# A change to a kernel

A Trainium2 kernel in raw Bass. Each change is traced through the code before it is run; then its result is given, and at the end why.

## The inputs

From the reference program:

~~~python
kernel_name = 'mk_gnn_preln_d1_gnn_r8_49c34e'
_drawn_inputs = setup_inputs
def setup_inputs(seed: int=0):
    np.random.seed(seed)
    _w = jnp.asarray
    def _rec_inputs():
        import jax
        import jax.numpy as jnp
        _gk = jax.random.key(seed)
        x = -0.000202 + 1 * jax.random.normal(jax.random.fold_in(_gk, 1), (12500, 128), jnp.float32)
        _s = jax.random.randint(jax.random.fold_in(_gk, 2), (200000,), 0, 12500, jnp.int32)
        _d = jax.random.randint(jax.random.fold_in(_gk, 3), (200000,), 0, 12500, jnp.int32)
        _loop = jnp.arange(12500, dtype=jnp.int32)
        src = jnp.concatenate([_s, _d, _loop])
        dst = jnp.concatenate([_d, _s, _loop])
        _o = jnp.argsort(dst, stable=True)
        src = src[_o]
        dst = dst[_o]
        edge_attr_64 = 0.000155561 + 1.00019 * jax.random.normal(jax.random.fold_in(_gk, 11), (412500, 64), jnp.float32)
        return (x, src, dst, edge_attr_64)
    x, src, dst, edge_attr_64 = _rec_inputs()
    def _L0_gnn_setup():
        import jax, jax.numpy as jnp
        import numpy as np
        N_NODES, N_EDGES = (6250, 75000)
        NODE_DIM, EDGE_DIM = (128, 64)
        H, HD = (4, 32)
        key = jax.random.key(seed)
        k = jax.random.split(key, 6)
        node_features = jax.random.normal(k[0], (N_NODES, NODE_DIM), jnp.float32)
        edge_indices = jax.random.randint(k[1], (2, N_EDGES), 0, N_NODES, jnp.int32)
        edge_features = jax.random.normal(k[2], (N_EDGES, EDGE_DIM), jnp.float32)
        W_node = jax.random.normal(k[3], (H * HD, NODE_DIM), jnp.float32) / np.sqrt(NODE_DIM).astype(np.float32)
        W_edge = jax.random.normal(k[4], (H * HD, EDGE_DIM), jnp.float32) / np.sqrt(EDGE_DIM).astype(np.float32)
        a = jax.random.normal(k[5], (H, 3 * HD), jnp.float32)
        return {'node_features': node_features, 'edge_indices': edge_indices, 'edge_features': edge_features, 'W_node': W_node, 'W_edge': W_edge, 'a': a}
    _L0_gnn_all = _L0_gnn_setup()
    _L0_gnn_in = {k: v for k, v in _L0_gnn_all.items() if k in ('W_node', 'W_edge', 'a')}
    del _L0_gnn_all
    return {'x': x, 'src': src, 'dst': dst, 'edge_attr_64': edge_attr_64, 'L0_gnn_W_node': _L0_gnn_in['W_node'], 'L0_gnn_W_edge': _L0_gnn_in['W_edge'], 'L0_gnn_a': _L0_gnn_in['a']}
def setup_inputs(seed=0):
    import zlib
    import numpy as np
    out = dict(_drawn_inputs(seed))
    spreads = {}
    factors = {}
    for name, (base, spread) in spreads.items():
        noise = np.random.default_rng([zlib.crc32(name.encode()), seed]).standard_normal(out[name].shape)
        drawn = base * np.exp(spread * noise) if base else spread * noise
        out[name] = jnp.asarray(drawn.astype(out[name].dtype))
    for name, factor in factors.items():
        out[name] = (out[name] * factor).astype(out[name].dtype)
    return out
~~~

## The kernel

This version passes the check below. Parts that the changes do not touch are left out, as marked.

~~~python
import concourse.bass as bass
from concourse import mybir
from contextlib import ExitStack
P = 128
N = 12500
E = 412500
D = 128
H = 4
HD = 32
K = 64
W = 98
NP = P * W
T = 3224
KB = 13
BLOCKS = T // KB
PAIRS2 = BLOCKS // 2
SLOTS = 4
HB = HD + 1
VAL = H * HB
ROW = VAL + H
COL = KB + 1
CL = 512
CE = P * T // CL
SENTINEL = 16000
BIG = 2.0 ** 126
EPS = 1e-5
NG = 7
STEPS = W // NG
UN = 8
ITERS = BLOCKS // UN
RING = 8
PIECES = 8
PT = T // PIECES
def graph_attention_kernel(nc, x, x_t, src, dstf, dst16, lasts, ends, first, ea, w_node, w_node_t, a_blk, we2,
                           ident_c, centre_c, cols_c, out):
    fp32, bf16, i32, i16 = mybir.dt.float32, mybir.dt.bfloat16, mybir.dt.int32, mybir.dt.int16
    ALU = mybir.AluOpType
    ACT = mybir.ActivationFunctionType
    ds = bass.ds
    rows = nc.dram_tensor("rows_scratch", [NP, ROW], fp32).ap()
    tnode_d = nc.dram_tensor("tnode_scratch", [NP, H], fp32).ap()
    rest_d = nc.dram_tensor("rest_scratch", [NP, 1], fp32).ap()
    tdst_d = nc.dram_tensor("tdst_scratch", [P * T + NP, H], fp32).ap()
    state_d = nc.dram_tensor("state_scratch", [P * T + 1, ROW], fp32).ap()
    ctx = ExitStack()
    with ctx:
        def sb(name, shape, dt):
            return ctx.enter_context(nc.sbuf_tensor(name, shape, dt))
        def ps(name, cols):
            return ctx.enter_context(nc.psum_tensor(name, [P, cols], fp32))
        def sem(name):
            return ctx.enter_context(nc.semaphore(name))
        big = sb("big", [P, T * H], fp32)
        td = big[:, :].rearrange("p (t h) -> p t h", h=H)
        hT = big[:, 0:NP]
        xr = big[:, 0:NP].rearrange("p (w d) -> p w d", d=D)
        idx = sb("idx", [P, 2, SLOTS * KB], i32)
        slots = sb("slots", [P, SLOTS * KB, ROW], fp32)
        V = sb("V", [P, 2, ROW * COL], fp32)
        R = sb("R", [P, 2, KB, ROW], fp32)
        eab = sb("eab", [P, 2, KB * P], fp32)
        pen = sb("pen", [P, BLOCKS, H, COL], bf16)
        pen_a = sb("pen_a", [P, T], bf16)
        att = sb("att", [P, H * COL], fp32)
        z = sb("z", [P, H * KB], fp32)
        z2 = sb("z2", [P, H * KB], fp32)
        dm = sb("dm", [P, H * KB], fp32)
        D1 = sb("D1", [P, 2, H * KB], fp32)
        D2 = sb("D2", [P, 2, H * COL], fp32)
        w_att = sb("w_att", [P, 2 * H], fp32)
        w_ext = sb("w_ext", [P, D + 2 * H], fp32)
        w_raw = sb("w_raw", [P, D], fp32)
        we_raw = sb("we_raw", [P, 2 * K], fp32)
        a_sb = sb("a_sb", [P, 3 * H], fp32)
        ident = sb("ident", [P, P], fp32)
        centre = sb("centre", [P, P], fp32)
        cols = sb("cols", [P, W + 4], fp32)
        last_b = sb("last_b", [P, CL], fp32)
        half_n = sb("half_n", [P, W + 1], fp32)
        sgn = sb("sgn", [P, W + 1], fp32)
        chunk_i = sb("chunk_i", [P, W + 1], i32)
        within = sb("within", [P, W + 1], fp32)
        cnt = sb("cnt", [P, W + 1], fp32)
        deg = sb("deg", [P, W], fp32)
        none_f = sb("none_f", [P, W], fp32)
        pick = sb("pick", [P, W], fp32)
        put_i = sb("put_i", [P, W], i32)
        get_i = sb("get_i", [P, W], i32)
        rest = sb("rest", [P, W], fp32)
        tnode = sb("tnode", [P, W, H], fp32)
# ... lines 91 to 95 left out
        ends_s = sb("ends_s", [P, 4], fp32)
        first_i = sb("first_i", [P, 1], i32)
        t_first = sb("t_first", [P, H], fp32)
        x_first = sb("x_first", [P, D], fp32)
        rest_first = sb("rest_first", [P, 1], fp32)
        s_first = sb("s_first", [P, ROW], fp32)
        flag = sb("flag", [P, 8], fp32)
        fe_i = sb("fe_i", [P, 1], i32)
        fix_i = sb("fix_i", [P, 1], i32)
        assert UN % (2 * SLOTS) == 0 and BLOCKS % UN == 0 and T % PIECES == 0
        slot_flat = slots[:, :, :].rearrange("p a b -> p (a b)")
        sq = [slot_flat[:, k * NG * P:(k + 1) * NG * P] for k in range(2)]
        row_t = [slot_flat[:, 2 * NG * P + k * NG * ROW:2 * NG * P + (k + 1) * NG * ROW].rearrange("p (w r) -> p w r", r=ROW)
# ... lines 109 to 113 left out
        junk = pen[:, :, :, :].rearrange("p a b c -> p (a b c)")
        junk_a = [junk[:, k * CL:(k + 1) * CL] for k in range(9)]
        junk_v = [junk[:, 9 * CL + k * CE:9 * CL + (k + 1) * CE] for k in range(RING)]
        junk_w = V[:, 1, :].bitcast(bf16)[:, 0:T]
        A = ps("A", 2048)
# ... lines 119 to 123 left out
        var_p = [ps_x[:, 0:W // 2], ps_w[:, 0:W // 2]]
        centred = [A[:, k * 1024:k * 1024 + NG * P] for k in range(2)]
        WE = D + 2 * H
        proj = [(0, 3, ps_ae[0]), (3, 6, ps_ae[1]), (6, 7, ps_w)]
        loaded_x = [sem(f"loaded_x{k}") for k in range(STEPS)]
        loaded_w, loaded_ends, loaded_dst, loaded_lasts = (
            sem("loaded_w"), sem("loaded_ends"), sem("loaded_dst"), sem("loaded_lasts"))
        filled, tdst_filled, zeroed, zero_stored = sem("filled"), sem("tdst_filled"), sem("zeroed"), sem("zero_stored")
        half_done, w_done, w_copied, consts = sem("half_done"), sem("w_done"), sem("w_copied"), sem("consts")
        centre_done, squared, var_done, var_copied, rstd_done, projected, rows_ready = (
            sem("centre_done"), sem("squared"), sem("var_done"), sem("var_copied"), sem("rstd_done"),
            sem("projected"), sem("rows_ready"))
        rows_stored = [sem(f"rows_stored{k}") for k in range(2)]
        chunk_ready, chunk_dma, chunk_used = sem("chunk_ready"), [sem(f"chunk_dma{k}") for k in range(RING)], sem("chunk_used")
        put_ready, tnode_stored, scattered, rest_ready, rest_stored = (
            sem("put_ready"), sem("tnode_stored"), sem("scattered"), sem("rest_ready"), sem("rest_stored"))
        pen_a_done, pen_set, pen_done, first_dma, flags_done = (
            sem("pen_a_done"), sem("pen_set"), sem("pen_done"), sem("first_dma"), sem("flags_done"))
        td_dma = [sem(f"td_dma{k}") for k in range(PIECES)]
        idx_dma = [sem(f"idx_dma{k}") for k in range(2)]
        ea_dma = [sem(f"ea_dma{k}") for k in range(2)]
        gather_dma = [sem(f"gather_dma{k}") for k in range(SLOTS)]
        store_dma = [sem(f"store_dma{k}") for k in range(2)]
        ae_done, logits_done, d_ready, w_ready, a_ready, val_done, scanned, copied = (
            sem("ae_done"), sem("logits_done"), sem("d_ready"), sem("w_ready"), sem("a_ready"), sem("val_done"),
            sem("scanned"), sem("copied"))
        end_packed, end_t, mf_done, fac_done, sf_done, end_back, fix_gather, fix_max, fix_exp, fix_ready, fix_dma = (
            sem("end_packed"), sem("end_t"), sem("mf_done"), sem("fac_done"), sem("sf_done"), sem("end_back"),
            sem("fix_gather"), sem("fix_max"), sem("fix_exp"), sem("fix_ready"), sem("fix_dma"))
        get_dma = [sem(f"get_dma{k}") for k in range(STEPS)]
        slots_taken = sem("slots_taken")
        em_done, group_done, stored = sem("em_done"), sem("group_done"), sem("stored")
        x_again = [sem(f"x_again{k}") for k in range(STEPS // 2)]
        block = ctx.enter_context(nc.Block())
        def after(eng, s, v):
            if not (isinstance(v, int) and v <= 0):
                eng.wait_ge(s, v)
        def loop(eng, body):
            for q in range(UN):
                body(0, q)
            with eng.Fori(1, ITERS) as it:
                for q in range(UN):
                    body(it, q)
        EB = ITERS * UN
        hk = lambda a: a.rearrange("p (h t) -> p h t", h=H)
        vcols = lambda k: V[:, k, :].rearrange("p (c t) -> p c t", t=COL)
        mcols = lambda k: V[:, k, VAL * COL:ROW * COL]
        def tail_views():
            f = {}
            o = 0
            def take(n, parts=P):
                nonlocal o
                a = v_tail[0:parts, o:o + n]
                o += n
                return a
            f["pk"], f["pm"] = take(VAL), take(VAL)
            f["pw"], f["mk"] = take(P), take(P)
            f["mf"], f["e1"], f["e2"], f["sf"] = take(P + 1), take(P), take(P), take(P + 1)
            f["nm"] = take(P)
            assert o <= ROW * COL
            r0 = R[:, 0, :, :].rearrange("p a b -> p (a b)")
            q = 0
            def more(n, parts=P):
                nonlocal q
                a = r0[0:parts, q:q + n]
                q += n
                return a
# ... lines 191 to 196 left out
            f["dg"] = more(NG * H)
            assert q <= KB * ROW
            return f
        @block.sync
        def _(sp):
            sp.dma_start(last_b[:, :], lasts.broadcast_to([P, CL])).then_inc(loaded_lasts, 16)
            sp.dma_start(cols[:, :], cols_c).then_inc(loaded_lasts, 16)
            for a, b in ((w_raw, w_node), (we_raw, we2), (a_sb, a_blk), (centre, centre_c), (ident, ident_c)):
                sp.dma_start(a[:, :], b).then_inc(loaded_w, 16)
            sp.dma_start(w_ext[:, 0:D], w_node_t).then_inc(loaded_w, 16)
            for g in range(STEPS):
                sp.dma_start(hT[:, g * NG * P:(g + 1) * NG * P], x_t[:, g * NG * P:(g + 1) * NG * P]).then_inc(loaded_x[g], 16)
            sp.dma_start(dst_s, dstf).then_inc(loaded_dst, 16)
            sp.dma_start(ends_s[:, :], ends).then_inc(loaded_ends, 16)
            sp.dma_start(first_i[:, :], first).then_inc(loaded_ends, 16)
            sp.wait_ge(zeroed, 1)
            sp.dma_start(state_d[P * T:P * T + 1, :], zero_row[:, :]).then_inc(zero_stored, 16)
            sp.wait_ge(filled, 1)
            td_rows = tdst_d[0:P * T, :].rearrange("(p t) h -> p (t h)", p=P)
            for k in range(H):
                sp.dma_start(td_rows[:, k * T:(k + 1) * T], fill).then_inc(tdst_filled, 16)
            sp.dma_start(idx[:, 0, :], src[:, 0:SLOTS * KB]).then_inc(idx_dma[0], 16)
            for g in range(STEPS):
                sp.wait_ge(rows_ready, g + 1)
                sp.dma_start(rows.rearrange("(p w) r -> p w r", p=P)[:, g * NG:(g + 1) * NG, :], row_t[g % 2]).then_inc(rows_stored[g % 2], 16)
                if g == 6:
                    sp.wait_ge(tdst_filled, 64)
                    for d in range(2):
                        sp.dma_start(eab[:, d, :], ea[d * P:(d + 1) * P, :]).then_inc(ea_dma[d], 16)
            sp.dma_start(tnode_d.rearrange("(p w) h -> p (w h)", p=P), tnode[:, :, :].rearrange("p w h -> p (w h)")).then_inc(tnode_stored, 16)
            sp.wait_ge(rest_ready, 1)
            sp.dma_start(rest_d.rearrange("(p w) a -> p (w a)", p=P), rest[:, :]).then_inc(rest_stored, 16)
            sp.wait_ge(scattered, 16 * W)
            for k in range(PIECES):
                a, b = k * PT * H, (k + 1) * PT * H
                sp.dma_start(big[:, a:b], td_rows[:, a:b]).then_inc(td_dma[k], 16)
            state_rows = state_d[0:P * T, :].rearrange("(p t) r -> p (t r)", p=P)
            def store(b, k):
                sp.wait_ge(copied, b + 1)
                sp.dma_start(state_rows[:, ds(b * (KB * ROW), KB * ROW)], R[:, k, :, :].rearrange("p t r -> p (t r)")).then_inc(store_dma[k], 16)
            def body(it, q):
                i = it * UN + q
                if q % SLOTS == 0:
                    j = it * 2 + q // SLOTS
                    after(sp, gather_dma[SLOTS - 1], j * (16 * KB))
                    sp.dma_start(idx[:, 1 - q // SLOTS, :], src[:, ds(j * (SLOTS * KB) + SLOTS * KB, SLOTS * KB)]).then_inc(idx_dma[1 - q // SLOTS], 16)
                if q % 2 == 0:
                    d = it * (UN // 2) + q // 2
                    sp.wait_ge(ae_done, d + 1)
                    sp.dma_start(eab[:, q // 2 % 2, :], ea[ds(d * P + 2 * P, P), :]).then_inc(ea_dma[q // 2 % 2], 16)
                if not (isinstance(i, int) and i == 0):
                    store(i - 1, 1 - q % 2)
            loop(sp, body)
            store(EB - 1, 1)
            sp.wait_ge(d_ready, EB)
            for m in range(STEPS // 2):
                a, b = m * 2 * NG, (m + 1) * 2 * NG
                sp.dma_start(xr[:, a:b, :], x.rearrange("(p w) d -> p w d", p=P)[:, a:b, :]).then_inc(x_again[m], 16)
            o = out[0:NP, :].rearrange("(p w) d -> p w d", p=P)
            for g in range(STEPS):
                sp.wait_ge(group_done, g + 1)
                sp.dma_start(o[:, g * NG:(g + 1) * NG, :], xr[:, g * NG:(g + 1) * NG, :]).then_inc(stored, 16)
            sp.wait_ge(stored, 16 * STEPS)
            sp.wait_ge(fix_dma, 16)
        @block.gpsimd
        def _(pool):
            def gather(buf, table, index, done):
                pool.indirect_dma_start(buf, None, table, bass.IndirectOffsetOnAxis(ap=index, axis=0)).then_inc(done, 16)
            def scatter(table, index, buf, done):
                pool.indirect_dma_start(table, bass.IndirectOffsetOnAxis(ap=index, axis=0), buf, None).then_inc(done, 16)
            nc.gpsimd.memset(minus_half[:, :], -0.5)
            pool.drain()
            pool.wait_ge(loaded_lasts, 32)
            nc.gpsimd.tensor_tensor(half_n[:, :], cols[:, 0:W + 1], minus_half[:, 0:1].broadcast_to([P, W + 1]), ALU.add).then_inc(half_done, 1)
            def rstd_of(part):
                a, b = part * W // 2, (part + 1) * W // 2
                pool.wait_ge(var_copied, part + 1)
                nc.gpsimd.tensor_tensor(rstd[:, a:b], var_s[:, a:b], minus_half[:, a:b], ALU.pow).then_inc(rstd_done, 1)
            for k in range(W + 1):
                if k % 9 == 0:
                    pool.wait_ge(chunk_ready, k // 9 + 1)
                if k >= RING:
                    pool.wait_ge(chunk_used, k - RING + 1)
                gather(ring[:, k % RING, :], dst16[:, :], chunk_i[:, k:k + 1], chunk_dma[k % RING])
            rstd_of(0)
            rstd_of(1)
            pool.wait_ge(tdst_filled, 64)
            pool.wait_ge(put_ready, 1)
            for g in range(STEPS):
                pool.wait_ge(rows_ready, g + 1)
                for n in range(NG):
                    k = g * NG + n
                    scatter(tdst_d[:, :], put_i[:, k:k + 1], tnode[:, k, :], scattered)
            pool.wait_ge(loaded_ends, 32)
            pool.wait_ge(tnode_stored, 16)
            gather(t_first[:, :], tnode_d[:, :], first_i[:, 0:1], first_dma)
            for k in range(2):
                pool.wait_ge(rows_stored[k], 16 * (STEPS // 2))
            def body(it, q):
                s = q % SLOTS
                if s == 0:
                    pool.wait_ge(idx_dma[q // SLOTS], it * 16 + 16)
                after(pool, val_done, it * UN + q - SLOTS + 1)
                pool.sem_inc(slots_taken, 1)
                for j in range(KB):
                    gather(slots[:, s * KB + j, :], rows[:, :], idx[:, q // SLOTS, s * KB + j:s * KB + j + 1], gather_dma[s])
            loop(pool, body)
            pool.wait_ge(rest_stored, 16)
            gather(x_first[:, :], x[:, :], first_i[:, 0:1], first_dma)
            gather(rest_first[:, :], rest_d[:, :], first_i[:, 0:1], first_dma)
            pool.wait_ge(flags_done, 1)
            pool.wait_ge(zero_stored, 16)
            for k in range(2):
                pool.wait_ge(store_dma[k], 16 * (BLOCKS // 2))
            pool.wait_ge(val_done, BLOCKS)
            gather(s_first[:, :], state_d[:, :], fe_i[:, 0:1], fix_gather)
            for g in range(STEPS):
                if g >= 7:
                    pool.wait_ge(group_done, g - 6)
                for n in range(NG):
                    k = g * NG + n
                    gather(slots[:, k % 49, :], state_d[:, :], get_i[:, k:k + 1], get_dma[g])
            pool.wait_ge(fix_ready, 1)
            pool.wait_ge(stored, 16 * STEPS)
            scatter(out[:, :], fix_i[:, 0:1], x_first[:, :], fix_dma)
        @block.scalar
        def _(act):
            act.wait_ge(half_done, 1)
            act.wait_ge(loaded_lasts, 32)
            def count_chunks(m):
                for k in range(9 * m, 9 * m + 9):
                    nc.scalar.activation(junk_a[k % 9], last_b[:, :], ACT.Sign, bias=half_n[:, k:k + 1], scale=-1.0, accum_out=sgn[:, k:k + 1])
                act.drain()
                nc.scalar.activation(chunk_i[:, 9 * m:9 * m + 9], sgn[:, 9 * m:9 * m + 9], ACT.Copy, bias=CL / 2.0, scale=0.5).then_inc(chunk_ready, 1)
            def copy_weights():
                act.wait_ge(w_done, 1)
                act.wait_ge(consts, 1)
                nc.scalar.copy(w_ext[:, D:D + 2 * H], ps_x[:, 128:128 + 2 * H])
                nc.scalar.copy(w_att[0:K, 0:H], ps_x[0:K, 256:256 + H])
                nc.scalar.copy(w_att[K:2 * K, H:2 * H], ps_x[K:2 * K, 256:256 + H]).then_inc(w_copied, 1)
            def node_step(g):
                act.wait_ge(centre_done, g + 1)
                after(act, var_done, g - 1)
                nc.scalar.activation(sq[g % 2], centred[g % 2], ACT.Square)
                nc.scalar.activation(hT[:, g * NG * P:(g + 1) * NG * P], centred[g % 2], ACT.Relu).then_inc(squared, 1)
            count_chunks(0)
            copy_weights()
            for g in range(STEPS):
                node_step(g)
                if g < 10:
                    count_chunks(g + 1)
            act.wait_ge(pen_a_done, 1)
            act.wait_ge(pen_set, 1)
            for h in range(H):
                last = nc.scalar.activation(pen[:, :, h, 1:COL], pen_a[:, :].rearrange("p (b t) -> p b t", t=KB), ACT.Relu)
            last.then_inc(pen_done, 1)
            def body(it, q):
                i = it * UN + q
                v = q % 2
                act.wait_ge(d_ready, i + 1)
                after(act, val_done, i - 1)
                nc.scalar.activation(w_exp[v], D1[:, v, :], ACT.Exp).then_inc(w_ready, 1)
                after(act, scanned, i)
                nc.scalar.activation(a_all.rearrange("p (h v t) -> p h v t", h=H, v=HB),
                                     D2[:, v, :].rearrange("p (h a t) -> p h a t", h=H, a=1).broadcast_to([P, H, HB, COL]),
                                     ACT.Exp).then_inc(a_ready, 1)
                if not (isinstance(i, int) and i == 0):
                    copy_state(i - 1, 1 - v, it, q)
            def copy_state(b, k, it, q):
                if isinstance(b, int):
                    after(act, store_dma[k], 16 * (b // 2))
                else:
                    after(act, store_dma[k], it * (8 * UN) + 16 * ((q - 1) // 2))
                nc.scalar.copy(R[:, k, :, :], vcols(k)[:, :, 1:COL].rearrange("p c t -> p t c")).then_inc(copied, 1)
            loop(act, body)
            act.wait_ge(scanned, EB)
            copy_state(EB - 1, 1, 0, 0)
            act.wait_ge(mf_done, 1)
            f = tail_views()
            nc.scalar.activation(f["e1"], f["e1"], ACT.Exp)
            nc.scalar.activation(f["e2"], f["e2"], ACT.Exp)
            nc.scalar.activation(f["g1"], f["g1"], ACT.Exp)
            nc.scalar.activation(f["g2"], f["g2"], ACT.Exp).then_inc(fac_done, 1)
            act.wait_ge(fix_max, 1)
            nc.scalar.activation(f["fx"], f["fx"], ACT.Exp).then_inc(fix_exp, 1)
            for g in range(STEPS):
                act.wait_ge(get_dma[g], 16 * NG)
                after(act, group_done, g - 1)
                k = g * NG % 49
                nc.scalar.activation(f["em"][g % 2], slots[:, k:k + NG, VAL:ROW], ACT.Exp, scale=-1.0).then_inc(em_done, 1)
        @block.vector
        def _(dve):
            nc.vector.memset(fill, -BIG)
            nc.vector.memset(zero_row[:, :], 0.0)
            nc.vector.memset(ones[:, :], 1.0)
            nc.vector.memset(w_att[:, :], 0.0)
            nc.vector.memset(D2[:, :, :], -BIG)
# ... lines 394 to 396 left out
            dve.drain().then_inc(filled, 1)
            dve.sem_inc(zeroed, 1)
            dve.sem_inc(consts, 1)
            def count_within(k):
                dve.wait_ge(chunk_dma[k % RING], 16 * (k // RING + 1))
                nc.vector.tensor_scalar(junk_v[k % RING], ring[:, k % RING, :], cols[:, k:k + 1], None, ALU.is_lt, ALU.add,
                                        accum_out=within[:, k:k + 1]).then_inc(chunk_used, 1)
            def variance(part):
                a, b = part * W // 2, (part + 1) * W // 2
                dve.wait_ge(var_done, 7 * (part + 1))
                nc.vector.tensor_scalar(var_s[:, a:b], var_p[part], 1.0 / D, EPS, ALU.mult, ALU.add).then_inc(var_copied, 1)
            def project_copy(g):
                dve.wait_ge(projected, g + 1)
                dve.wait_ge(rstd_done, 1 if g < 7 else 2)
                after(dve, rows_stored[g % 2], 16 * (g // 2))
                for a, b, bank in proj:
                    v = bank[:, 0:(b - a) * WE].rearrange("p (w r) -> p w r", r=WE)
# ... lines 414 to 455 left out
            nc.vector.scalar_tensor_tensor(get_i[:, :], cnt[:, 1:W + 1], -1.0, pick[:, :], ALU.add, ALU.add)
            for g in range(STEPS):
                project_copy(g)
            nc.vector.memset(pen[:, :, :, 0:1], -BIG).then_inc(pen_set, 1)
# ... lines 460 to 469 left out
            nc.vector.tensor_scalar(flag[:, 5:6], flag[:, 5:6], -1.0, 1.0, ALU.mult, ALU.add)
            nc.vector.tensor_tensor(flag[:, 7:8], ends_s[:, 1:2], cols[:, W + 2:W + 3], ALU.subtract)
            dve.drain()
            nc.vector.tensor_tensor(flag[:, 6:7], flag[:, 0:1], flag[:, 5:6], ALU.mult)
            dve.drain()
            nc.vector.tensor_tensor(flag[:, 7:8], flag[:, 7:8], flag[:, 6:7], ALU.mult)
            dve.drain()
            nc.vector.tensor_tensor(fix_i[:, :], flag[:, 7:8], cols[:, W + 2:W + 3], ALU.add).then_inc(flags_done, 1)
            def targets(k):
                dve.wait_ge(td_dma[k], 16)
                a, b = k * PT, (k + 1) * PT
                if k == 0:
                    dve.wait_ge(first_dma, 16)
                    nc.vector.tensor_copy(td[:, 0, :], t_first[:, :])
                    dve.drain()
                for h in range(H):
                    nc.vector.tensor_tensor_scan(td[:, a:b, h], pen_a[:, a:b], td[:, a:b, h],
                                                 td[:, a - 1, h:h + 1] if k else -BIG, ALU.min, ALU.max)
            def logits(it, q):
                i = it * UN + q
                v = q % 2
                s = q % SLOTS
                dve.wait_ge(gather_dma[s], it * (32 * KB) + 16 * KB * (q // SLOTS + 1))
                nc.vector.tensor_tensor(hk(z[:, :]), slots[:, s * KB:(s + 1) * KB, VAL:ROW].rearrange("p t h -> p h t"),
                                        td[:, ds(i * KB, KB), :].rearrange("p t h -> p h t"), ALU.add)
                dve.drain()
                if v == 0:
                    dve.wait_ge(ae_done, it * (UN // 2) + q // 2 + 1)
                nc.vector.tensor_tensor(hk(z2[:, :]), hk(z[:, :]),
                                        ps_ae[q // 2 % 2][:, v * H * KB:(v + 1) * H * KB].rearrange("p (t h) -> p h t", h=H),
                                        ALU.add).then_inc(logits_done, 1)
                dve.drain()
                nc.vector.scalar_tensor_tensor(hk(att[:, :])[:, :, 1:COL], hk(z2[:, :]), 0.2, hk(z2[:, :]), ALU.mult, ALU.max)
                dve.drain()
                after(dve, copied, i - 1)
                nc.vector.tensor_tensor_scan(mcols(v), pen[:, ds(i, 1), :, :].rearrange("p a h t -> p (a h t)"), att[:, :], 0.0, ALU.min, ALU.max)
                dve.drain()
                after(dve, a_ready, i - 1)
                nc.vector.tensor_tensor(hk(D1[:, v, :]), hk(att[:, :])[:, :, 1:COL], hk(mcols(v))[:, :, 1:COL], ALU.subtract)
                nc.vector.tensor_tensor(hk(dm[:, :]), hk(mcols(v))[:, :, 0:KB], hk(mcols(v))[:, :, 1:COL], ALU.subtract)
                nc.vector.tensor_copy(hk(att[:, :])[:, :, 0:1], hk(mcols(v))[:, :, KB:COL])
                dve.drain()
                nc.vector.scalar_tensor_tensor(hk(D2[:, v, :])[:, :, 1:COL], pen[:, ds(i, 1), :, 1:COL].rearrange("p a h t -> p (a h) t"),
                                               -BIG, hk(dm[:, :]), ALU.add, ALU.add)
                dve.drain().then_inc(d_ready, 1)
            def sums(b, k, s, fresh):
                dve.wait_ge(w_ready, b + 1)
                v4 = vcols(k)[:, 0:VAL, :].rearrange("p (h v) t -> p h v t", h=H)
                nc.vector.tensor_tensor(v4[:, :, :, 1:COL],
                                        slots[:, s * KB:(s + 1) * KB, 0:VAL].rearrange("p t (h v) -> p h v t", h=H),
                                        w_exp[k].rearrange("p (h a t) -> p h a t", h=H, a=1).broadcast_to([P, H, HB, KB]),
                                        ALU.mult).then_inc(val_done, 1)
                if fresh:
                    nc.vector.memset(vcols(k)[:, 0:VAL, 0:1], 0.0)
                else:
                    nc.vector.tensor_copy(vcols(k)[:, 0:VAL, 0:1], vcols(1 - k)[:, 0:VAL, KB:COL])
                dve.drain()
# ... lines 527 to 530 left out
            dve.drain()
            def body(it, q):
                first_block = isinstance(it, int) and q == 0
                logits(it, q)
                if isinstance(it, int) and q < PIECES - 1:
                    targets(q + 1)
                if not first_block:
                    sums(it * UN + q - 1, 1 - q % 2, (q - 1) % SLOTS, isinstance(it, int) and q == 1)
            loop(dve, body)
            dve.drain()
            sums(EB - 1, 1, SLOTS - 1, False)
            dve.drain()
            f = tail_views()
# ... lines 544 to 551 left out
            nc.vector.tensor_copy(f["pw"], flag[:, 3:4].broadcast_to([P, P]))
            dve.wait_ge(store_dma[0], 16 * (BLOCKS // 2))
            nc.vector.memset(f["mf"], 0.0)
            nc.vector.memset(f["mf4"], 0.0)
# ... lines 556 to 612 left out
            dg = f["dg"].rearrange("p (w h) -> p w h", h=H)
            for g in range(STEPS):
                k = g * NG % 49
                rows_g = slots[:, k:k + NG, 0:VAL].rearrange("p w (h v) -> p w h v", h=H)
                dve.wait_ge(em_done, g + 1)
                nc.vector.tensor_tensor(dg, f["em"][g % 2], rest[:, g * NG:(g + 1) * NG].rearrange("p (w b) -> p w b", b=1).broadcast_to([P, NG, H]), ALU.mult)
# ... lines 619 to 632 left out
        def _(pe):
# ... lines 634 to 638 left out
            def centring(g):
                pe.wait_ge(loaded_x[g], 16)
                after(pe, squared, g - 1)
                for a, b in ((0, 512), (512, NG * P)):
                    last = mm(centred[g % 2][:, a:b], centre[:, :], hT[:, g * NG * P + a:g * NG * P + b], start=True, stop=True)
                last.then_inc(centre_done, 1)
            centring(0)
            pe.wait_ge(w_copied, 1)
            for g in range(STEPS):
                if g + 1 < STEPS:
                    centring(g + 1)
                pe.wait_ge(squared, g + 1)
# ... lines 651 to 653 left out
            pe.wait_ge(var_copied, 2)
            for g in range(STEPS):
                after(pe, rows_ready, g)
                for a, b, bank in proj:
                    for n in range(a, b):
                        last = mm(bank[:, (n - a) * WE:(n - a + 1) * WE], hT[:, (g * NG + n) * P:(g * NG + n + 1) * P], w_ext[:, :],
                                  start=True, stop=True)
                last.then_inc(projected, 1)
            pe.wait_ge(rows_ready, STEPS)
            def body(it, q):
                if q % 2 == 0:
                    k = q // 2 % 2
                    pe.wait_ge(ea_dma[k], it * 32 + 16 * (q // 4 + 1))
                    after(pe, logits_done, it * UN + q - 2)
                    for n in range(KB):
                        last = mm(ps_ae[k][:, n * 2 * H:(n + 1) * 2 * H], eab[:, k, n * P:(n + 1) * P], w_att[:, :], start=True, stop=True)
                    last.then_inc(ae_done, 1)
# ... lines 671 to 682 left out
def kernel(**inputs):
    import numpy as _np
    import concourse.bacc as _bacc
    from concourse import mybir as _mybir
    from concourse.bass_utils import run_bass_kernel_spmd as _run
    x = _np.asarray(inputs["x"])
    src = _np.asarray(inputs["src"])
    dst = _np.asarray(inputs["dst"])
    ea = _np.asarray(inputs["edge_attr_64"])
    w_node = _np.asarray(inputs["L0_gnn_W_node"])
    w_edge = _np.asarray(inputs["L0_gnn_W_edge"])
    att = _np.asarray(inputs["L0_gnn_a"])
    f4 = _np.float32
    xp = _np.zeros((NP, D), f4)
    xp[:N] = x
    xt = xp.reshape(P, W, D).transpose(2, 1, 0).reshape(D, NP)
    srcp = _np.zeros(P * T, _np.int32)
    srcp[:E] = src
    dstp = _np.full(P * T, SENTINEL, _np.int32)
    dstp[:E] = dst
    dst2 = dstp.reshape(P, T)
    dst512 = dstp.reshape(CL, CE)
    ends = _np.full((P, 4), -1.0, f4)
    ends[1:, 0] = dst2[:-1, -1]
    ends[:, 1] = dst2[:, 0]
    ends[:, 2] = dst2[:, -1]
    ends[:-1, 3] = dst2[1:, 0]
    eap = _np.zeros((P * T, K), f4)
    eap[:E] = ea
    eat = eap.reshape(P, PAIRS2, KB, 2, K).transpose(1, 3, 4, 2, 0).reshape(PAIRS2 * P, KB * P)
    eat = _np.concatenate([eat, _np.zeros((2 * P, KB * P), f4)])
    a_blk = _np.zeros((P, 3 * H), f4)
    for h in range(H):
        for k in range(3):
            a_blk[h * HD:(h + 1) * HD, k * H + h] = att[h, k * HD:(k + 1) * HD]
    cols = _np.zeros((P, W + 4), f4)
    cols[:, :W + 1] = _np.arange(P)[:, None] * W + _np.arange(W + 1)[None, :]
    cols[:, W + 1] = _np.arange(P) * T
    cols[:, W + 2] = NP + _np.arange(P)
    given = {
        "x": xp, "x_t": xt, "src": _np.concatenate([srcp.reshape(P, T), _np.zeros((P, SLOTS * KB), _np.int32)], axis=1), "dstf": dst2.astype(f4), "dst16": dst512.astype(_np.int16),
        "lasts": dst512[:, -1].astype(f4).reshape(1, CL), "ends": ends, "first": dst2[:, 0:1], "ea": eat,
        "w_node": w_node, "w_node_t": w_node.T, "a_blk": a_blk, "we2": _np.concatenate([w_edge, w_edge], axis=1),
        "ident": _np.eye(P, dtype=f4), "centre": (_np.eye(P) - 1.0 / P).astype(f4), "cols": cols,
    }
    nc = _bacc.Bacc("TRN2", target_bir_lowering=False, num_devices=1)
    arrays, args = {}, []
    for name, a in given.items():
        a = _np.ascontiguousarray(a)
        arrays[f"in_{name}_dram"] = a
        args.append(nc.dram_tensor(f"in_{name}_dram", a.shape, _mybir.dt.from_np(a.dtype), kind="ExternalInput").ap())
    args.append(nc.dram_tensor("out_0_dram", (NP + P, D), _mybir.dt.float32, kind="ExternalOutput").ap())
    graph_attention_kernel(nc, *args)
    r = _run(nc, [arrays], core_ids=[0])
    return r.results[0]["out_0_dram"][:N]
~~~

## The check

Each version is built for the chip and then run in the instruction-level simulator with its race detector on. The run must end, and the outputs must be finite and agree with the reference within bounds. A version can fail by a data race, a semaphore race, a deadlock, NaN or inf, wrong values, a read of memory that it has not written, or a refusal by the build. The simulator fills memory that was never written with NaN and refuses most reads of bytes that still belong to an earlier tile.

## Change 1, to the kernel above

~~~diff
--- before.py
+++ after.py
@@ -29,9 +29,12 @@
 UN = 8
 ITERS = BLOCKS // UN
 RING = 8
+KP = KB - 1
+SPN = 64
+ACN = P - SPN
 PIECES = 8
 PT = T // PIECES
-def graph_attention_kernel(nc, x, x_t, src, dstf, dst16, lasts, ends, first, ea, w_node, w_node_t, a_blk, we2,
+def graph_attention_kernel(nc, x, x_t, src, dstf, dst16, lasts, ends, first, single, ea, w_node, w_node_t, a_blk, we2,
                            ident_c, centre_c, cols_c, out):
     fp32, bf16, i32, i16 = mybir.dt.float32, mybir.dt.bfloat16, mybir.dt.int32, mybir.dt.int16
     ALU = mybir.AluOpType
@@ -55,6 +58,7 @@
         hT = big[:, 0:NP]
         xr = big[:, 0:NP].rearrange("p (w d) -> p w d", d=D)
         idx = sb("idx", [P, 2, SLOTS * KB], i32)
+        sidx = sb("sidx", [1, 2, SLOTS * P], i32)
         slots = sb("slots", [P, SLOTS * KB, ROW], fp32)
         V = sb("V", [P, 2, ROW * COL], fp32)
         R = sb("R", [P, 2, KB, ROW], fp32)
@@ -143,6 +147,10 @@
         idx_dma = [sem(f"idx_dma{k}") for k in range(2)]
         ea_dma = [sem(f"ea_dma{k}") for k in range(2)]
         gather_dma = [sem(f"gather_dma{k}") for k in range(SLOTS)]
+        sidx_dma = [sem(f"sidx_dma{k}") for k in range(2)]
+        row_dma_sp = [sem(f"row_dma_sp{k}") for k in range(UN)]
+        row_dma_act = [sem(f"row_dma_act{k}") for k in range(UN)]
+        sidx_taken = sem("sidx_taken")
         store_dma = [sem(f"store_dma{k}") for k in range(2)]
         ae_done, logits_done, d_ready, w_ready, a_ready, val_done, scanned, copied = (
             sem("ae_done"), sem("logits_done"), sem("d_ready"), sem("w_ready"), sem("a_ready"), sem("val_done"),
@@ -151,13 +159,21 @@
             sem("end_packed"), sem("end_t"), sem("mf_done"), sem("fac_done"), sem("sf_done"), sem("end_back"),
             sem("fix_gather"), sem("fix_max"), sem("fix_exp"), sem("fix_ready"), sem("fix_dma"))
         get_dma = [sem(f"get_dma{k}") for k in range(STEPS)]
-        slots_taken = sem("slots_taken")
+        slots_taken, block_begun, act_rows, sp_rows = sem("slots_taken"), sem("block_begun"), sem("act_rows"), sem("sp_rows")
         em_done, group_done, stored = sem("em_done"), sem("group_done"), sem("stored")
         x_again = [sem(f"x_again{k}") for k in range(STEPS // 2)]
         block = ctx.enter_context(nc.Block())
         def after(eng, s, v):
             if not (isinstance(v, int) and v <= 0):
                 eng.wait_ge(s, v)
+        def single_rows(eng, q, p0, n, done):
+            half, base = q // SLOTS, q % SLOTS * P
+            for a in range(p0, p0 + n, 16):
+                _, at = nc.values_load_multi_w_load_instructions(
+                    sidx[0:1, half, base + a:base + a + 16], engines=(eng.engine,), min_val=0, max_val=NP - 1,
+                    skip_runtime_bounds_check_because="node numbers of the input")
+                for j in range(16):
+                    eng.dma_start(slots[a + j:a + j + 1, q % SLOTS * KB + KP, :], rows[ds(at[j], 1), :]).then_inc(done, 16)
         def loop(eng, body):
             for q in range(UN):
                 body(0, q)
@@ -216,6 +232,8 @@
             for k in range(H):
                 sp.dma_start(td_rows[:, k * T:(k + 1) * T], fill).then_inc(tdst_filled, 16)
             sp.dma_start(idx[:, 0, :], src[:, 0:SLOTS * KB]).then_inc(idx_dma[0], 16)
+            for k in range(2):
+                sp.dma_start(sidx[:, k, :], single[:, k * SLOTS * P:(k + 1) * SLOTS * P]).then_inc(sidx_dma[k], 16)
             for g in range(STEPS):
                 sp.wait_ge(rows_ready, g + 1)
                 sp.dma_start(rows.rearrange("(p w) r -> p w r", p=P)[:, g * NG:(g + 1) * NG, :], row_t[g % 2]).then_inc(rows_stored[g % 2], 16)
@@ -230,6 +248,11 @@
             for k in range(PIECES):
                 a, b = k * PT * H, (k + 1) * PT * H
                 sp.dma_start(big[:, a:b], td_rows[:, a:b]).then_inc(td_dma[k], 16)
+            for k in range(2):
+                sp.wait_ge(rows_stored[k], 16 * (STEPS // 2))
+                sp.wait_ge(sidx_dma[k], 16)
+            for q in range(2):
+                single_rows(sp, q, 0, SPN, row_dma_sp[q])
             state_rows = state_d[0:P * T, :].rearrange("(p t) r -> p (t r)", p=P)
             def store(b, k):
                 sp.wait_ge(copied, b + 1)
@@ -238,7 +261,7 @@
                 i = it * UN + q
                 if q % SLOTS == 0:
                     j = it * 2 + q // SLOTS
-                    after(sp, gather_dma[SLOTS - 1], j * (16 * KB))
+                    after(sp, gather_dma[SLOTS - 1], j * (16 * KP))
                     sp.dma_start(idx[:, 1 - q // SLOTS, :], src[:, ds(j * (SLOTS * KB) + SLOTS * KB, SLOTS * KB)]).then_inc(idx_dma[1 - q // SLOTS], 16)
                 if q % 2 == 0:
                     d = it * (UN // 2) + q // 2
@@ -246,8 +269,22 @@
                     sp.dma_start(eab[:, q // 2 % 2, :], ea[ds(d * P + 2 * P, P), :]).then_inc(ea_dma[q // 2 % 2], 16)
                 if not (isinstance(i, int) and i == 0):
                     store(i - 1, 1 - q % 2)
+                ahead(it, q)
+            def ahead(it, q):
+                a = (q + 2) % UN
+                if a % SLOTS == 0:
+                    sp.wait_ge(sidx_dma[a // SLOTS], it * 16 + (16 if q + 2 < UN else 32))
+                after(sp, val_done, it * UN + q - 1)
+                sp.sem_inc(sp_rows, 1)
+                single_rows(sp, a, 0, SPN, row_dma_sp[a])
+                if a % SLOTS == SLOTS - 1:
+                    sp.wait_ge(sidx_taken, it * UN + q + 1)
+                    sp.dma_start(sidx[:, a // SLOTS, :],
+                                 single[:, ds((it * 2 + (q + 2) // SLOTS) * (SLOTS * P) + 2 * SLOTS * P, SLOTS * P)]).then_inc(sidx_dma[a // SLOTS], 16)
             loop(sp, body)
             store(EB - 1, 1)
+            for k in range(2):
+                sp.wait_ge(sidx_dma[k], (ITERS + 1) * 16)
             sp.wait_ge(d_ready, EB)
             for m in range(STEPS // 2):
                 a, b = m * 2 * NG, (m + 1) * 2 * NG
@@ -298,7 +335,7 @@
                     pool.wait_ge(idx_dma[q // SLOTS], it * 16 + 16)
                 after(pool, val_done, it * UN + q - SLOTS + 1)
                 pool.sem_inc(slots_taken, 1)
-                for j in range(KB):
+                for j in range(KP):
                     gather(slots[:, s * KB + j, :], rows[:, :], idx[:, q // SLOTS, s * KB + j:s * KB + j + 1], gather_dma[s])
             loop(pool, body)
             pool.wait_ge(rest_stored, 16)
@@ -309,6 +346,9 @@
             for k in range(2):
                 pool.wait_ge(store_dma[k], 16 * (BLOCKS // 2))
             pool.wait_ge(val_done, BLOCKS)
+            for a in range(2):
+                pool.wait_ge(row_dma_sp[a], (ITERS + 1) * 16 * SPN)
+                pool.wait_ge(row_dma_act[a], (ITERS + 1) * 16 * ACN)
             gather(s_first[:, :], state_d[:, :], fe_i[:, 0:1], fix_gather)
             for g in range(STEPS):
                 if g >= 7:
@@ -362,12 +402,25 @@
                                      ACT.Exp).then_inc(a_ready, 1)
                 if not (isinstance(i, int) and i == 0):
                     copy_state(i - 1, 1 - v, it, q)
+                a = (q + 2) % UN
+                if a % SLOTS == 0:
+                    act.wait_ge(sidx_dma[a // SLOTS], it * 16 + (16 if q + 2 < UN else 32))
+                    act.sem_inc(act_rows, 1)
+                after(act, val_done, i - 1)
+                act.sem_inc(act_rows, 1)
+                single_rows(act, a, SPN, ACN, row_dma_act[a])
+                act.sem_inc(sidx_taken, 1)
             def copy_state(b, k, it, q):
                 if isinstance(b, int):
                     after(act, store_dma[k], 16 * (b // 2))
                 else:
                     after(act, store_dma[k], it * (8 * UN) + 16 * ((q - 1) // 2))
                 nc.scalar.copy(R[:, k, :, :], vcols(k)[:, :, 1:COL].rearrange("p c t -> p t c")).then_inc(copied, 1)
+            for k in range(2):
+                act.wait_ge(rows_stored[k], 16 * (STEPS // 2))
+                act.wait_ge(sidx_dma[k], 16)
+            for q in range(2):
+                single_rows(act, q, SPN, ACN, row_dma_act[q])
             loop(act, body)
             act.wait_ge(scanned, EB)
             copy_state(EB - 1, 1, 0, 0)
@@ -489,7 +542,11 @@
                 i = it * UN + q
                 v = q % 2
                 s = q % SLOTS
-                dve.wait_ge(gather_dma[s], it * (32 * KB) + 16 * KB * (q // SLOTS + 1))
+                dve.wait_ge(gather_dma[s], it * (32 * KP) + 16 * KP * (q // SLOTS + 1))
+                dve.sem_inc(block_begun, 1)
+                dve.wait_ge(row_dma_sp[q], it * (16 * SPN) + 16 * SPN)
+                dve.sem_inc(block_begun, 1)
+                dve.wait_ge(row_dma_act[q], it * (16 * ACN) + 16 * ACN)
                 nc.vector.tensor_tensor(hk(z[:, :]), slots[:, s * KB:(s + 1) * KB, VAL:ROW].rearrange("p t h -> p h t"),
                                         td[:, ds(i * KB, KB), :].rearrange("p t h -> p h t"), ALU.add)
                 dve.drain()
@@ -707,6 +764,8 @@
     ends[:, 1] = dst2[:, 0]
     ends[:, 2] = dst2[:, -1]
     ends[:-1, 3] = dst2[1:, 0]
+    single = _np.zeros((1, (BLOCKS + 3 * SLOTS) * P), _np.int32)
+    single[0, :BLOCKS * P] = srcp.reshape(P, BLOCKS, KB)[:, :, KB - 1].T.reshape(-1)
     eap = _np.zeros((P * T, K), f4)
     eap[:E] = ea
     eat = eap.reshape(P, PAIRS2, KB, 2, K).transpose(1, 3, 4, 2, 0).reshape(PAIRS2 * P, KB * P)
@@ -721,7 +780,7 @@
     cols[:, W + 2] = NP + _np.arange(P)
     given = {
         "x": xp, "x_t": xt, "src": _np.concatenate([srcp.reshape(P, T), _np.zeros((P, SLOTS * KB), _np.int32)], axis=1), "dstf": dst2.astype(f4), "dst16": dst512.astype(_np.int16),
-        "lasts": dst512[:, -1].astype(f4).reshape(1, CL), "ends": ends, "first": dst2[:, 0:1], "ea": eat,
+        "lasts": dst512[:, -1].astype(f4).reshape(1, CL), "ends": ends, "first": dst2[:, 0:1], "single": single, "ea": eat,
         "w_node": w_node, "w_node_t": w_node.T, "a_blk": a_blk, "we2": _np.concatenate([w_edge, w_edge], axis=1),
         "ident": _np.eye(P, dtype=f4), "centre": (_np.eye(P) - 1.0 / P).astype(f4), "cols": cols,
     }
~~~

### Trace

1. The hunks in order.
- Constants: KP=12, SPN=64, ACN=64; new input `single`.
- `sidx` [1,2,512] i32.
- Semaphores: `sidx_dma` 2, `row_dma_sp` 8, `row_dma_act` 8, `sidx_taken`, `block_begun`, `act_rows`, `sp_rows`.
- `single_rows`: register loads from `sidx`, then one row DMA per partition into slot column 12.
- SP: two `sidx` loads, rows for blocks 0 and 1, `gather_dma` threshold with KP, `ahead` per block, a closing `sidx_dma` wait.
- Pool: 12 gathers per block, tail waits on `row_dma_*[0..1]`.
- ACT: a prologue and a per-block fetch for partitions 64..127.
- DVE: three waits before the logits.
- Host: `single` of 260*128 entries.

2. Space. `sidx` takes 4096 bytes per partition. The printed tensors add to about 170,000 bytes: big 51584, slots 28288, pen 27776, V 15232, R 14144, eab 13312, pen_a 6448, the rest about 13,000. The Trainium skill's SBUF page gives about 208 KiB usable. Lines 91 to 95 are left out, so the total cannot be formed, but about 43,000 bytes remain for them and `sidx`. Semaphores: 117 printed before plus 22 is 139, of the 256 on the core, of which some are reserved.

3. Is the right node fetched? The host writes `single[b*128+p] = srcp[p, b*13+12]`. `single_rows` for block q reads half `q // SLOTS`, base `q % SLOTS * P`, entry `base + a + j`, and writes partition a+j, column `q % SLOTS * KB + KP`, which is column 12 of the slot. Pool writes columns 0..11 of the same slot. SP covers partitions 0..63 and ACT 64..127, so all 13 columns on 128 partitions are written, with no overlap.

4. Does each `sidx` half hold the right blocks? At it=0, q=1, a=3, the reload offset is (0+0)*512+1024, blocks 8..11, into half 0. At q=5, a=7, the offset is 1*512+1024, blocks 12..15, into half 1. Block 8 is fetched at q=6 after `sidx_dma[0]` >= 32, the second load. Block 12 is fetched at it=1, q=2 after `sidx_dma[1]` >= 32. Block 16 at it=1, q=6 waits for 48, the third load of half 0. The last reload, it=30, q=5, starts at 61*512+1024=32256 and ends at 32768, inside 33280. Totals are 16+31*16=512=(ITERS+1)*16, matching the closing wait.

5. Can a reload overwrite entries still to be read? SP has issued its own register loads for block a before the DMA. ACT's reads are covered by `sp.wait_ge(sidx_taken, it * UN + q + 1)`: at i=1 the value is 2, reached after ACT bodies 0 and 1, which read blocks 2 and 3. Blocks 0 and 1 were read earlier in ACT's prologue. At i=5 the value is 6, after block 7. The register loads and `sem_inc` are both sequencer work on one stream, so the increment follows the reads. Consecutive loads of a half do not share an open count: the i=9 load follows SP's own wait for 32 at i=6.

6. Can a row DMA overwrite a slot in use? Body i fetches block i+2 into slot (i-2)%4. `after(sp, val_done, it * UN + q - 1)` and `after(act, val_done, i - 1)` ask for i-1, so sums through block i-2 have read the slot; the increment sits on the reading multiply itself, and the logits read precedes it. i=0 and i=1 need no wait for slots 2 and 3. At i=2 the value is 1, block 0 done, slot 0. At i=247 block 249 goes to slot 1, value 246, so block 245 is done.

7. The slots also alias `sq` and `row_t` from the node phase. Both prologues wait `rows_stored[k]` for 16*7=112, which follows the last project copy, and that copy follows the variance readers of `sq`. These waits also cover the DRAM rows before any row is read. Lines 109 to 113 are left out; Pool begins writing the same slots behind the same `rows_stored` waits and waits for no main-loop DVE read for its first four blocks. Pool's extra earlier waits concern counting, the variance, scatters and ends, while SP has waited `scattered` and ACT `pen_a_done`. No printed reader is left open.

8. Does DVE see complete rows? Each block has 64 DMAs of 16 on `row_dma_sp[q]` and the same on `row_dma_act[q]`; the waits are it*1024+1024. For q=0 the prologue gives 1024, and body 6 fills to 2048, wanted at it=1. The next round on one semaphore starts only when `val_done` shows the previous block used, after DVE met its wait, so counts from two rounds cannot mix. The DMA page of the Trainium skill says only the full count means landed; all 64 DMAs must finish for the wait to pass. A [1,136] row may use fewer than 16 engines, but HWDGE still posts 16 in total.

9. Gather counts: `gather_dma[s]` gains 192 per block; DVE waits it*384+192*(q//4+1), and SP waits j*192 before reloading `idx`. At j=1 this is the end of block 3, the last reader of half 0. Closed.

10. The tail. The extra blocks 248 and 249 fetch row 0 into slots 0 and 1. The tail gathers reuse those slots. Pool waits `row_dma_sp[0..1]` and `row_dma_act[0..1]` for 32*1024=32768, exactly prologue plus 31 rounds. Semaphores 2..7 end at 31744 and DVE waited for all of it. Is 32768 a legal semaphore value? The Trainium skill does not say; no printed line bounds it, so a small risk remains.

11. Is there a cycle? SP body i waits for `copied` i and `val_done` i-1, and at q=1,5 for ACT body i. ACT body i needs `d_ready` i+1, so logits(i), whose rows came from SP and ACT bodies i-2. `copied` i needs sums(i-1), run after logits(i) in DVE body i. ACT's `store_dma` wait for block i-1 needs the store of block i-3, in SP body i-2. ACT's `sidx_dma` wait at q=2 or q=6 needs the reload of an earlier round or of q=1, whose `sidx_taken` came from ACT body 1. At the start SP loads `sidx` and td before its fetches. Every dependence points backward, so no cycle appears.

12. Legality. Row DMAs are plain fp32 copies from SP and ACT, with no cast, source at a DRAM offset from a register, destination a single partition. Indices are 0..12499 or 0, inside NP-1=12543. Each load takes 16 values into registers, 4 groups per block and engine; register allocation belongs to the builder. `block_begun`, `act_rows` and `sp_rows` are never waited on, so they gate nothing.

13. Weighing. No order, count or index is left open. The riskiest new access is the row DMA into slot (i-2)%4, closed by the `val_done` waits of i-1; the `sidx` reload is closed by `sidx_taken`. What remains is builder-side: the count of 32768 and the register use. The forecast is that the version passes.

Verdict before the run: it passes the check (chance of passing: 77 in 100).

### Result

The version passed the check. It also gave the right result on a Trainium2 chip.

## Why change 1 passed

A near version failed with a semaphore race:

~~~text
SemaphoreRace: The program ends on core 0 but no engine of the core is ordered after these semaphore increments. Wait for each on core 0 before the program ends (a plain Pool drain also waits for Pool's own DMAs):
  semaphore $172 sidx_dma1: SP (I-7562) (incremented it to 512)
~~~

From that version to this one:

~~~diff
--- before.py
+++ after.py
@@ -284,4 +284,6 @@
             loop(sp, body)
             store(EB - 1, 1)
+            for k in range(2):
+                sp.wait_ge(sidx_dma[k], (ITERS + 1) * 16)
             sp.wait_ge(d_ready, EB)
             for m in range(STEPS // 2):
~~~

The easiest place to break was the end of the program. `sidx` is reloaded once per half in each of the 31 rounds, the last rounds included, though the last reloads feed no block that is used.

Half 0's final reload, at it=30, q=1, brings `sidx_dma[0]` to 16 + 31·16 = 512. SP's own wait at q=6, `it * 16 + 32`, is 512, and so covers it. Half 1's final reload comes at q=5. The last wait on `sidx_dma[1]`, at q=2, asks for 30·16 + 16 = 496. Nothing in the loop waits for 512.

The near version lacked the two closing lines, and its message names exactly this: `sidx_dma1`, "incremented it to 512". In this version `sp.wait_ge(sidx_dma[k], (ITERS + 1) * 16)` waits for 32·16 = 512 on both halves.

The surplus row fetches for blocks 248 and 249 have the same need. Pool's waits on `row_dma_sp[a]` and `row_dma_act[a]` for 32·1024 = 32768 cover them. Inside the loop, the `val_done` waits of i-1 protect the slots and `sidx_taken` protects the index halves.

The trace in hindsight. The forecast was right. Step 4 decided the point the near version shows: it recounted 512 and matched it to the closing wait. It did not say that only half 1 depends on that wait, and step 13 ranked the slot and `sidx` reuse as the risk instead.

Step 2 is false in "the rest about 13,000": the remaining printed tensors before `sidx` add to 14,292 bytes, which makes the printed total 171,076 and leaves about 41,800 of about 212,800. The conclusion stands.

Steps 2 and 7 touched left-out lines. The pass and the right result on the chip settle the doubts over space, register use and the semaphore value 32768.

To carry over. When a prefetch loop also reloads in its last round, compare each semaphore's final count with the last value any engine waits for, separately for each buffer half, and check that some engine is ordered after the last DMA increment before the end; a wait that reaches that count gives this.
